# A change to a kernel

A Trainium2 kernel in raw Bass. Each change is traced through the code before it is run; then its result is given, and at the end why.

## The inputs

From the reference program:

~~~python
kernel_name = 'mk_seq_postln_d1_jaxref_r8_fb465f'
_drawn_inputs = setup_inputs
def setup_inputs(seed: int=0):
    np.random.seed(seed)
    _w = jnp.asarray
    def _L0_attn_setup():
        import jax, jax.numpy as jnp
        import numpy as np
        HEADS = 16
        DIM_HEAD = 64
        HEIGHT = 16
        KERNEL = 5
        DILATION = 1
        ALPHA = 32 ** 2
        def stable_softmax(t, axis=-1, alpha=ALPHA):
            t = t / alpha
            t = t - jax.lax.stop_gradient(jnp.max(t, axis=axis, keepdims=True))
            return jax.nn.softmax(t * alpha, axis=axis)
        key = jax.random.key(seed)
        ks = jax.random.split(key, 5)
        b, n, dim = (4, 4097, 128)
        inner = HEADS * DIM_HEAD
        x = jax.random.normal(ks[0], (b, n, dim), dtype=jnp.float32)
        w_qkv = jax.random.normal(ks[1], (dim, 3 * inner), dtype=jnp.float32) * dim ** (-0.5)
        w_out = jax.random.normal(ks[2], (inner, dim), dtype=jnp.float32) * inner ** (-0.5)
        b_out = jax.random.normal(ks[3], (dim,), dtype=jnp.float32) * 0.02
        w_th = jax.random.normal(ks[4], (HEADS, HEADS), dtype=jnp.float32) * HEADS ** (-0.5)
        return {'x': x, 'w_qkv': w_qkv, 'w_out': w_out, 'b_out': b_out, 'w_th': w_th}
    _L0_attn_in = _L0_attn_setup()
    def _L0_ffn_setup():
        import jax, jax.numpy as jnp
        import numpy as np
        EPS = 1e-08
        def _ternary_linear(x, w):
            alpha = jnp.mean(jnp.abs(w))
            w_t = jnp.sign(w) * (jnp.abs(w) > 0.5 * alpha).astype(w.dtype)
            w_q = w + jax.lax.stop_gradient(w_t - w)
            d = x.shape[-1]
            rms = jnp.sqrt(jnp.sum(x * x, axis=-1, keepdims=True)) / jnp.sqrt(jnp.asarray(d, x.dtype))
            x_norm = x / (rms + EPS)
            return jnp.einsum('bsd,fd->bsf', x_norm, w_q)
        key = jax.random.key(seed)
        k1, k2, k3 = jax.random.split(key, 3)
        d_model, d_ff = (128, 512)
        B, S = (4, 512)
        x = jax.random.normal(k1, (B, S, d_model), dtype=jnp.float32)
        w_up = jax.random.normal(k2, (d_ff, d_model), dtype=jnp.float32) * 0.02
        w_down = jax.random.normal(k3, (d_model, d_ff), dtype=jnp.float32) * 0.02
        return {'x': x, 'w_up': w_up, 'w_down': w_down}
    _L0_ffn_in = _L0_ffn_setup()
    _d = {'L0_attn_x': _L0_attn_in['x'], 'L0_attn_w_qkv': _L0_attn_in['w_qkv'], 'L0_attn_w_out': _L0_attn_in['w_out'], 'L0_attn_b_out': _L0_attn_in['b_out'], 'L0_attn_w_th': _L0_attn_in['w_th'], 'L0_ffn_w_up': _L0_ffn_in['w_up'], 'L0_ffn_w_down': _L0_ffn_in['w_down']}
    _x0 = _d['L0_attn_x']
    _d['L0_attn_x'] = jax.random.normal(jax.random.fold_in(jax.random.key(seed), 1), (2, 1024, 128), dtype=_x0.dtype)
    del _x0
    return _d
def setup_inputs(seed=0):
    import zlib
    import numpy as np
    out = dict(_drawn_inputs(seed))
    spreads = {}
    factors = {'L0_attn_b_out': 2.782}
    for name, (base, spread) in spreads.items():
        noise = np.random.default_rng([zlib.crc32(name.encode()), seed]).standard_normal(out[name].shape)
        drawn = base * np.exp(spread * noise) if base else spread * noise
        out[name] = jnp.asarray(drawn.astype(out[name].dtype))
    for name, factor in factors.items():
        out[name] = (out[name] * factor).astype(out[name].dtype)
    return out
~~~

## The kernel

This version passes the check below. Parts that the changes do not touch are left out, as marked.

~~~python
import concourse.bass as bass
from concourse import mybir
from contextlib import ExitStack
F32 = mybir.dt.float32
F32R = mybir.dt.float32r
BF16 = mybir.dt.bfloat16
ALU = mybir.AluOpType
ACT = mybir.ActivationFunctionType
AX = mybir.AxisListType
RADD = bass.bass_isa.ReduceOp.add
B, N, D = 2, 1024, 128
H, DH = 16, 64
INNER = H * DH
FF = 512
P = 128
BLK = 16
SEG = BLK + 1
WIN = 3 * SEG - 1
PITCH = 64
IL = 8
ITER_TOK = 512
ITERS = B * N // ITER_TOK
IBLK = ITER_TOK // BLK
CHUNK = 256
CBLK = CHUNK // BLK
CPAIR = CBLK // 2
STEP_BLK = 4
SLOTS = IBLK // STEP_BLK
TILES = 2 * STEP_BLK
NEG = -float(2.0 ** 100)
XCOLS = (IBLK + 2) * SEG
LEAD = 2 * BLK
XROWS = LEAD + ITER_TOK
SCALE = float(DH) ** -0.5
EPS_LN, EPS_RMS = 1e-5, 1e-8
TPI = ITER_TOK // P
NT = B * N // P
FT = FF // P
CONSTS = (-0.5, 0.5, -1.0, EPS_LN, EPS_RMS, 1.0 / FF)
MINUS_HALF, HALF, MINUS_ONE, C_EPS_LN, C_EPS_RMS, C_PER_FF = range(6)
def attention_ffn(nc, x, w_qkv, w_out, b_out, w_th, w_up, w_down, out, x_rows, bos_rows, pt_rows):
    ctx = ExitStack()
    with ctx:
        def sb(name, shape, dt=F32):
            return ctx.enter_context(nc.sbuf_tensor(name, shape, dt))
        def sem(name):
            return ctx.enter_context(nc.semaphore(name))
# ... lines 48 to 50 left out
        sel8 = sb("sel8", [P, IL])
        wth8 = sb("wth8", [P, H])
        kron = sb("kron", [P, P])
        zrow = sb("zrow", [LEAD, 2 * P])
        tsum = sb("tsum", [P, 8])
        v0T = sb("v0T", [P, 8 * B])
        consts = sb("consts", [P, len(CONSTS), TPI])
# ... lines 58 to 65 left out
        xq = sb("xq", [P, NT, P])
        with ExitStack() as queries:
            xTh = queries.enter_context(nc.sbuf_tensor("xTh", [P, B * N], F32R))
        attnT = sb("attnT", [P, B * N])
        xTl = sb("xTl", [P, B * N], F32R)
        xT17 = sb("xT17", [P, ITERS, IBLK + 2, SEG])
        xw = [sb(f"xw{i}", [P, CPAIR, 2, P], F32R) for i in range(2)]
        with ExitStack() as prep:
            def pb(name, shape, dt=F32):
                return prep.enter_context(nc.sbuf_tensor(name, shape, dt))
            wT = pb("wT", [P, 24, P])
            PT = pb("PT", [P, H, P])
# ... lines 78 to 80 left out
            R = pb("R", [P, H, P])
            w_ff = pb("w_ff", [P, 2, FF])
            tern = pb("tern", [P, 2, FF])
            xs = pb("xs", [P, NT, 2, P])
        with ExitStack() as attention:
            def ab(name, shape, dt=F32):
                return attention.enter_context(nc.sbuf_tensor(name, shape, dt))
# ... lines 88 to 91 left out
            AT = [ab(f"AT{i}", [P, 2, 512], F32R) for i in range(2)]
            Yb = [ab(f"Yb{i}", [P, CHUNK // IL, P]) for i in range(2)]
            E = [ab(f"E{i}", [P, TILES, PITCH]) for i in range(2)]
# ... lines 95 to 120 left out
        bank = [ctx.enter_context(nc.psum_tensor(f"bank{i}", [P, 512], F32)) for i in range(8)]
        S_BANK, Y_BANK, T_BANK, C_BANK, O_BANK = [0, 1], [2, 3], 4, [5, 6], 7
        s_xq = [sem(f"s_xq{i}") for i in range(2 * B)]
        s_wqkv = [sem(f"s_wqkv{c}") for c in range(3)]
        s_wout, s_small, s_wff = map(sem, ("s_wout", "s_small", "s_wff"))
        s_ident, s_pool, s_const, s_sel8, s_kron, s_zero = map(sem, (
            "s_ident", "s_pool", "s_const", "s_sel8", "s_kron", "s_zero"))
        s_fill, s_eva, s_evd = map(sem, ("s_fill", "s_evac_act", "s_evac_dve"))
        s_wop, s_xsh, s_xsl, s_pt, s_R = map(sem, ("s_wop", "s_xsh", "s_xsl", "s_pt", "s_R"))
        s_xrows = [sem(f"s_xrows{b}") for b in range(B)]
        s_asum, s_atot, s_thr, s_ternd, s_tern = map(sem, ("s_asum", "s_atot", "s_thr", "s_ternd", "s_tern"))
        s_mask, s_sel = sem("s_mask"), sem("s_sel")
        MASKS = 1 + 2 * 4 + 2
        s_win = [sem("s_win0"), sem("s_win1")]
        s_Y, s_Ye = sem("s_Y"), sem("s_Ye")
        s_S, s_max, s_sub, s_exp, s_sum, s_rec, s_norm = map(sem, (
            "s_S", "s_max", "s_sub", "s_exp", "s_sum", "s_rec", "s_norm"))
        s_T, s_ATh, s_ATl = map(sem, ("s_T", "s_ATh", "s_ATl"))
        s_C, s_CTh, s_CTl = map(sem, ("s_C", "s_CTh", "s_CTl"))
# ... lines 140 to 149 left out
        FILLS = ([("x", 0, 0, "AD")]
                 + [("w", i, (2, 3, 4, 5)[i], "ADAD"[i]) for i in range(4)]
                 + [("g", i, (6, 7, 0, 1)[i], "AD") for i in range(4)])
        BETWEEN = [[("x", 1, 4, "AD"), ("w", 4, 5, "A")],
                   [("w", 5, 6, "D"), ("p", 0, 4, "A"), ("p", 1, 5, "D")],
                   [("p", 2, 6, "A"), ("p", 3, 7, "D")],
                   [("x", 2, 4, "AD"), ("x", 3, 5, "AD")]]
        TAIL = ([("v0", 0, T_BANK, "D"), ("bos", 0, O_BANK, "D"), ("t", 0, 5, "A"), ("t", 1, 6, "D")]
                + [("m", i, O_BANK, "AD") for i in range(4)])
        LAG = 2
        IN_STEP = [TAIL[0:2], TAIL[2:4]] + [TAIL[4 + i:5 + i] for i in range(4)]
        ALLF = FILLS + sum(BETWEEN, []) + TAIL
        def fill_no(kind, i):
            return next(n for n, f in enumerate(ALLF) if f[:2] == (kind, i)) + 1
        def read_no(who, kind, i):
            return sum(who in f[3] for f in ALLF[:fill_no(kind, i)])
        def bank_free(eng, kind, i):
            n = fill_no(kind, i) - 1
            for before in reversed(ALLF[:n]):
                if before[2] == ALLF[n][2]:
                    if "A" in before[3]:
                        eng.wait_ge(s_eva, read_no("A", *before[:2]))
                    if "D" in before[3]:
                        eng.wait_ge(s_evd, read_no("D", *before[:2]))
                    return
        WDMAS = 2 * (3 + 1)
        XROW_DMAS = 1 + 2 * 2 + 1
        AHEAD_SUB = AHEAD_O = AHEAD_OE = 2
        AHEAD_S = AHEAD_HINV = AHEAD_DNE = 1
        AHEAD_C, AHEAD_CT, AHEAD_ATL = 9, 2 * (LAG + 1), LAG + 1
        AHEAD_T = AHEAD_ATH = AHEAD_NORM = LAG
        AHEAD_GELU = AHEAD_HT = AHEAD_HTL = AHEAD_SQ = AHEAD_BACK = 2
        AHEAD_OUT = AHEAD_Y2 = TPI + 1
        AHEAD_HRMS = 3
        STORES = 3
        AHEAD_STORE = 16 * STORES
        def since(I, j, d):
            return j >= d or I > 0
# ... lines 188 to 200 left out
        def f32(ap):
            return ap.bitcast(F32)
        block = ctx.enter_context(nc.Block())
        @block.sync
        def _(sp):
            def x_load(b):
                t0 = b * (NT // B)
                sp.dma_start(xq[:, t0:t0 + TPI, :], x[b, 1:1 + ITER_TOK, :].rearrange("(m p) c -> p m c", p=P)).then_inc(s_xq[2 * b], 16)
                if b == 0:
                    sp.dma_start(w_sb[1][:, :], w_qkv[:, INNER:2 * INNER]).then_inc(s_wqkv[1], 16)
                sp.dma_start(xq[:, t0 + TPI:t0 + 7, :], x[b, 1 + ITER_TOK:897, :].rearrange("(m p) c -> p m c", p=P)).then_inc(s_xq[2 * b + 1], 16)
                sp.dma_start(xq[0:127, t0 + 7, :], x[b, 897:1024, :]).then_inc(s_xq[2 * b + 1], 16)
            x_load(0)
            sp.dma_start(wo_sb[:, :, :], w_out.rearrange("(t p) n -> p t n", p=P)).then_inc(s_wout, 16)
            x_load(1)
            for k in range(IL):
                sp.dma_start(wth8[k:P:IL, :], w_th).then_inc(s_small, 16)
            sp.dma_start(b_sb[:, :], b_out.rearrange("(c o) -> c o", o=1)).then_inc(s_small, 16)
            for i in range(2):
                sp.dma_start(w_ff[:, i, :].rearrange("p (t d) -> p t d", t=FT) if i == 0 else w_ff[:, 1, :],
                             w_up.rearrange("(t p) d -> p t d", p=P) if i == 0 else w_down).then_inc(s_wff, 16)
            def rows_out(b):
                sp.dma_start(x_rows[2 * b, 0:LEAD, :], zrow[:, :]).then_inc(s_xrows[b], 16)
                for it in (2 * b, 2 * b + 1):
                    sp.dma_start(x_rows[it, LEAD:XROWS, :].rearrange("(m p) c -> p m c", p=P),
                                 xs[:, TPI * it:TPI * it + TPI, :, :].rearrange("p m s c -> p m (s c)")).then_inc(s_xrows[b], 16)
                    last = (b + 1) * (NT // B) - 1
                    sp.dma_start(bos_rows[it:it + 1, :], xs[127:128, last, :, :].rearrange("p s c -> p (s c)")).then_inc(s_xrows[b], 16)
                it = 2 * b + 1
                sp.dma_start(x_rows[it, 0:LEAD, :],
                             xs[P - LEAD:P, TPI * it - 1, :, :].rearrange("p s c -> p (s c)")).then_inc(s_xrows[b], 16)
            def window(I, par):
                for q in range(2):
                    for a in range(3):
                        m0, s0 = divmod(par * CHUNK + BLK * (q + a), 2 * BLK)
                        rows = x_rows.rearrange("i (m s) c -> i m s c", s=2 * BLK)
                        src = rows[I, m0:m0 + CPAIR, s0:s0 + BLK, :].rearrange("m r c -> r m c")
                        row = 64 * q + SEG * a
                        sp.dma_start(f32(xw[par][row:row + BLK, :, :, :]).rearrange("p m s c -> p m (s c)"),
                                     src).then_inc(s_win[par], 16)
                    row = 64 * q + BLK
                    sp.dma_start(f32(xw[par][row:row + SEG + 1:SEG, :, :, :]).rearrange("p m s c -> p m (s c)"),
                                 bos_rows[I, :].unsqueeze(0).unsqueeze(1).broadcast_to([2, CPAIR, 2 * P])).then_inc(s_win[par], 16)
            sp.wait_ge(s_zero, 1)
            sp.wait_ge(s_xsh, 1)
            sp.wait_ge(s_xsl, 1)
            rows_out(0)
            sp.wait_ge(s_eva, read_no("A", "p", 3))
            sp.wait_ge(s_evd, read_no("D", "p", 3))
            sp.dma_start(pt_rows.rearrange("g o c -> o g c"), PT[:, :, :]).then_inc(s_pt, 16)
            sp.wait_ge(s_xrows[0], 16 * XROW_DMAS)
            window(0, 0)
            window(0, 1)
            sp.wait_ge(s_pt, 16)
            sp.dma_start(R[:, :, :], pt_rows.rearrange("g (a b) c -> (g a) b c", a=IL)).then_inc(s_R, 16)
            sp.wait_ge(s_xsh, 2)
            sp.wait_ge(s_xsl, 2)
            rows_out(1)
            sp.wait_ge(s_xrows[1], 16 * XROW_DMAS)
            for I in range(1, ITERS):
                for par in range(2):
                    sp.wait_ge(s_C, AHEAD_C + 16 * I - 8 + 8 * par)
                    window(I, par)
            flat = out.rearrange("b n c -> (b n) c")
            sp.sem_inc(f_store, AHEAD_STORE)
            for b in range(B):
# ... lines 267 to 277 left out
        def _(pool):
            nc.gpsimd.memset(ident[:, :], 0.0).then_inc(s_pool, 1)
            pool.wait_ge(s_pool, 1)
            nc.gpsimd.affine_select(out=ident[:, :], in_=ident[:, :], compare_op=ALU.not_equal, fill=1.0,
                                    base=0, pattern=[[-1, P]], channel_multiplier=1).then_inc(s_ident, 1)
            nc.gpsimd.memset(zrow[:, :], 0.0).then_inc(s_zero, 1)
            nc.gpsimd.memset(xT17[:, 0:3:2, 0:2, 0:BLK], 0.0).then_inc(s_zero, 1)
            nc.gpsimd.memset(sel[:, :], 0.0).then_inc(s_const, 1)
            m = mask[:, :, :].rearrange("p v (r f q w) -> p v r f q w", r=2, f=2, q=2)
            nc.gpsimd.memset(mask[:, :, :], 0.0).then_inc(s_mask, 1)
            pool.wait_ge(s_mask, 1)
            n = 1
            for v in range(2):
# ... lines 291 to 297 left out
            for f in range(2):
                nc.gpsimd.memset(m[0:IL, 0, 0, f, :, 0:BLK], NEG)
                nc.gpsimd.memset(m[0:IL, 0, 0, f, 0, SEG:SEG + BLK], NEG).then_inc(s_mask, 1)
            for i in range(2):
                nc.gpsimd.memset(E[i][:, :, :], 0.0)
            for c, value in enumerate(CONSTS):
                nc.gpsimd.memset(consts[:, c, :], value)
            def x_low(b):
                t = slice(b * (NT // B), (b + 1) * (NT // B))
                pool.wait_ge(s_xsh, b + 1)
                nc.gpsimd.tensor_tensor(xs[:, t, 1, :], xq[:, t, :], xs[:, t, 0, :], ALU.subtract).then_inc(s_xsl, 1)
            pool.wait_ge(s_wout, 16)
            nc.gpsimd.tensor_copy(wo_p[:, :, :, :], wo_sb[:, :, :].rearrange("p t (b a) -> p t a b", a=IL)).then_inc(s_wop, 1)
            x_low(0)
            x_low(1)
            pool.wait_ge(s_asum, 2)
            nc.gpsimd.partition_all_reduce(tsum[:, 2:4], tsum[:, 0:2], P, RADD).then_inc(s_atot, 1)
            pool.sem_inc(s_norm, AHEAD_NORM)
            for I in range(ITERS):
                for j in range(SLOTS):
                    e = E[j % 2][:, :, 0:WIN]
                    pool.wait_ge(s_rec, SLOTS * I + j + 1)
                    nc.gpsimd.tensor_tensor(e, e, rc[j % 2][:, :].unsqueeze(2).broadcast_to([P, TILES, WIN]),
                                            ALU.mult).then_inc(s_norm, 1)
            tt = nc.gpsimd.tensor_tensor
            pool.sem_inc(f_hrms, AHEAD_HRMS)
            pool.sem_inc(f_hinv, AHEAD_HINV)
            def scale(g):
                pool.wait_ge(f_var, 4 * g + 4)
                tt(tiny[:, 0, :], mv[:, :, 1], consts[:, C_EPS_LN, :], ALU.add).then_inc(f_eps, 1)
                pool.wait_ge(f_eps, g + 1)
                tt(rstd[:, :], tiny[:, 0, :], consts[:, MINUS_HALF, :], ALU.pow).then_inc(f_rstd, 1)
            def up_scale(g):
# ... lines 331 to 364 left out
        def _(act):
            copy = lambda o, i, **k: nc.scalar.activation(o, i, ACT.Copy, **k)
            act.dma_start(w_sb[0][:, :], w_qkv[:, 0:INNER]).then_inc(s_wqkv[0], 16)
            for b in range(B):
                act.dma_start(xq[127:128, (b + 1) * (NT // B) - 1, :], x[b, 0:1, :]).then_inc(s_xq[2 * b + 1], 16)
            act.dma_start(w_sb[2][:, :], w_qkv[:, 2 * INNER:3 * INNER]).then_inc(s_wqkv[2], 16)
            def fills(fs):
                for kind, i, bk, who in fs:
                    if "A" not in who:
                        continue
                    act.wait_ge(s_fill, fill_no(kind, i))
                    if kind == "x":
                        copy(xTh[:, 512 * i:512 * (i + 1)], bank[bk][:, :]).then_inc(s_eva, 1)
                        if i % 2 == 1:
                            t = slice(i // 2 * (NT // B), (i // 2 + 1) * (NT // B))
                            copy(xs[:, t, 0, :].bitcast(F32R), xq[:, t, :]).then_inc(s_xsh, 1)
                    elif kind == "w":
                        copy(wT[:, 4 * i:4 * i + 4, :], bank[bk][:, :].rearrange("p (t c) -> p t c", t=4)).then_inc(s_eva, 1)
                    elif kind == "g":
                        hs = heads(i)
                        copy(Gh[:, hs[0]:hs[-1] + 1:2, :], bank[bk][:, :].rearrange("p (t c) -> p t c", t=4),
                             scale=SCALE).then_inc(s_eva, 1)
                    elif kind == "p":
                        hs = heads(i)
                        copy(PT[:, hs[0]:hs[-1] + 1:2, :], bank[bk][:, :].rearrange("p (t c) -> p t c", t=4)).then_inc(s_eva, 1)
                    elif kind == "m":
                        o = Mh[:, :, 32 * i:32 * i + 32].rearrange("p h (a b) -> p a h b", b=IL)
                        copy(o, bank[bk][:, :].rearrange("p (a h b) -> p a h b", a=4, b=IL)).then_inc(s_eva, 1)
                    elif kind == "t":
                        copy(wuT[:, :], bank[bk][:, :]).then_inc(s_eva, 1)
# ... lines 395 to 411 left out
            for I in range(ITERS):
                for j in range(SLOTS):
                    if j == 1 + LAG:
                        act.wait_ge(s_O, AHEAD_O + 2 * I - 1)
                    if j == 5 + LAG:
                        act.wait_ge(s_O, AHEAD_O + 2 * I)
                    if I == 0 and j == LAG:
                        for b in range(B):
                            act.wait_ge(s_xrows[b], 16 * XROW_DMAS)
                        act.wait_ge(s_pt, 16)
                    if since(I, j, LAG + 1):
                        ct_hi(j, 16 * I + 2 * (j - LAG - 1))
# ... lines 424 to 504 left out
        def _(dve):
# ... lines 506 to 508 left out
            def fills(fs):
                for kind, i, bk, who in fs:
                    if "D" not in who:
                        continue
                    dve.wait_ge(s_fill, fill_no(kind, i))
                    if kind == "x":
                        dve.wait_ge(s_eva, read_no("A", kind, i))
                        v.tensor_copy(xT17[:, i, 2:IBLK + 2, 0:BLK], bank[bk][:, :].rearrange("p (u s) -> p u s", s=BLK))
                        if i % 2 == 0:
                            v.tensor_copy(xT17[:, i + 1, 0:2, 0:BLK],
                                          bank[bk][:, 512 - LEAD:512].rearrange("p (u s) -> p u s", s=BLK))
                        else:
                            v.tensor_copy(xT17[:, i - 1:i + 1, :, BLK],
                                          bank[bk][:, 511:512].unsqueeze(2).broadcast_to([P, 2, IBLK + 2]))
                        o = slice(512 * i, 512 * (i + 1))
                        v.tensor_tensor(xTl[:, o], bank[bk][:, :], f32(xTh[:, o]), ALU.subtract).then_inc(s_evd, 1)
                    elif kind == "w":
                        v.tensor_copy(wT[:, 4 * i:4 * i + 4, :], bank[bk][:, :].rearrange("p (t c) -> p t c", t=4)).then_inc(s_evd, 1)
                    elif kind == "g":
                        hs = heads(i)
                        o = slice(hs[0], hs[-1] + 1, 2)
                        dve.wait_ge(s_eva, read_no("A", kind, i))
                        v.scalar_tensor_tensor(out=Gl[:, o, :], in0=bank[bk][:, :].rearrange("p (t c) -> p t c", t=4),
                                               scalar=SCALE, in1=f32(Gh[:, o, :]), op0=ALU.mult,
                                               op1=ALU.subtract).then_inc(s_evd, 1)
                    elif kind == "p":
                        hs = heads(i)
                        v.tensor_copy(PT[:, hs[0]:hs[-1] + 1:2, :], bank[bk][:, :].rearrange("p (t c) -> p t c", t=4)).then_inc(s_evd, 1)
                    elif kind == "m":
                        o = slice(32 * i, 32 * i + 32)
                        dve.wait_ge(s_eva, read_no("A", kind, i))
                        v.tensor_tensor(Ml[:, :, o].rearrange("p h (a b) -> p a h b", b=IL),
                                        bank[bk][:, :].rearrange("p (a h b) -> p a h b", a=4, b=IL),
                                        f32(Mh[:, :, o]).rearrange("p h (a b) -> p a h b", b=IL),
                                        ALU.subtract).then_inc(s_evd, 1)
                    elif kind == "t":
                        v.tensor_copy(wdT[:, :, :], bank[bk][:, :].rearrange("p (t c) -> p t c", t=4)).then_inc(s_evd, 1)
                    elif kind == "v0":
                        v.tensor_copy(v0T[:, :], bank[bk][:, 0:16]).then_inc(s_evd, 1)
                    elif kind == "bos":
                        v.tensor_copy(bosT[:, :], bank[bk][:, 0:B]).then_inc(s_evd, 1)
            fills(FILLS)
            dve.wait_ge(s_const, 1)
            v.tensor_copy(sel[0:IL, :].rearrange("p (h k) -> p h k", k=IL),
                          ident[0:IL, 0:IL].unsqueeze(1).broadcast_to([IL, H, IL])).then_inc(s_sel, 1)
            for fs in BETWEEN:
                fills(fs)
            dve.wait_ge(s_small, 16 * (IL + 1))
            dve.wait_ge(s_sel8, 1)
            v.tensor_tensor(kron[:, :].rearrange("p (h k) -> p h k", k=IL),
                            wth8[:, :].unsqueeze(2).broadcast_to([P, H, IL]),
                            sel8[:, :].unsqueeze(1).broadcast_to([P, H, IL]), ALU.mult).then_inc(s_kron, 1)
            dve.wait_ge(s_wff, 32)
            for k in range(2):
                v.tensor_reduce(tsum[:, k:k + 1], w_ff[:, k, :], AX.X, ALU.add, apply_absolute_value=True).then_inc(s_asum, 1)
            def ternary():
                dve.wait_ge(s_atot, 1)
                v.tensor_scalar(tsum[:, 4:6], tsum[:, 2:4], 1.0 / (FF * D), 0.5, ALU.mult, ALU.mult).then_inc(s_thr, 1)
                v.tensor_scalar(tsum[:, 6:8], tsum[:, 2:4], 1.0 / (FF * D), -0.5, ALU.mult, ALU.mult).then_inc(s_thr, 1)
                dve.wait_ge(s_thr, 2)
                for k in range(2):
                    v.tensor_scalar(tern[:, k, :], w_ff[:, k, :], tsum[:, 6 + k:7 + k], None, ALU.is_lt).then_inc(s_ternd, 1)
                dve.wait_ge(s_ternd, 2)
                for k in range(2):
                    v.scalar_tensor_tensor(out=w_ff[:, k, :], in0=w_ff[:, k, :], scalar=tsum[:, 4 + k:5 + k],
                                           in1=tern[:, k, :], op0=ALU.is_gt, op1=ALU.subtract).then_inc(s_tern, 1)
# ... lines 575 to 709 left out
        def _(pe):
# ... lines 711 to 720 left out
            def fills(fs):
                for kind, i, bk, who in fs:
                    bank_free(pe, kind, i)
                    bnk = bank[bk]
                    if kind in "gp" and i % 2 == 0:
                        even = bnk
                        continue
                    if kind == "x":
                        if i == 0:
                            pe.wait_ge(s_ident, 1)
                        pe.wait_ge(s_xq[i], 48 if i % 2 else 16)
                        for k in range(4):
                            ins = nc.tensor.transpose(bnk[:, P * k:P * k + P], xq[:, 4 * i + k, :], ident[:, :])
                    elif kind == "w":
                        pe.wait_ge(s_wqkv[i // 2], 16)
                        for k in range(4):
                            c = P * (4 * (i % 2) + k)
                            ins = nc.tensor.transpose(bnk[:, P * k:P * k + P], w_sb[i // 2][:, c:c + P], ident[:, :])
                    elif kind == "g":
                        if i == 1:
                            pe.wait_ge(s_eva, read_no("A", "w", 2))
                            pe.wait_ge(s_evd, read_no("D", "w", 3))
                        for k in range(4):
                            h, lo, hi = heads(i - 1)[k] // 2, slice(0, DH), slice(DH, P)
                            pair = mm(even[:, P * k:P * k + P], wT[lo, h, :], wT[lo, 8 + h, :], start=True, stop=True)
                            ins = mm(bnk[:, P * k:P * k + P], wT[hi, h, :], wT[hi, 8 + h, :], start=True, stop=True)
                        pair.then_inc(s_fill, 1)
                    elif kind == "p":
                        if i == 1:
                            pe.wait_ge(s_wop, 1)
                            pe.wait_ge(s_eva, read_no("A", "w", 4))
                            pe.wait_ge(s_evd, read_no("D", "w", 5))
                        for k in range(4):
                            h, lo, hi = heads(i - 1)[k] // 2, slice(0, DH), slice(DH, P)
                            pair = mm(even[:, P * k:P * k + P], wo_p[lo, h, :, :].rearrange("p a b -> p (a b)"),
                                      wT[lo, 16 + h, :], start=True, stop=True)
                            ins = mm(bnk[:, P * k:P * k + P], wo_p[hi, h, :, :].rearrange("p a b -> p (a b)"),
                                     wT[hi, 16 + h, :], start=True, stop=True)
                        pair.then_inc(s_fill, 1)
                    elif kind == "m":
                        if i == 0:
                            pe.wait_ge(s_R, 16)
                            pe.wait_ge(s_kron, 1)
                        for k in range(4):
                            ins = mm(bnk[:, P * k:P * k + P], R[:, 4 * i + k, :], kron[:, :], start=True, stop=True)
                    elif kind == "t":
                        pe.wait_ge(s_tern, 2)
                        for k in range(4):
                            ins = nc.tensor.transpose(bnk[:, P * k:P * k + P], w_ff[:, i, P * k:P * k + P], ident[:, :])
                    elif kind == "v0":
                        for k in range(8):
                            c = P * k
                            ins = mm(bnk[:, 2 * k:2 * k + 2], w_sb[2][:, c:c + P], xT17[:, 0:3:2, 0, BLK], start=True, stop=True)
                    elif kind == "bos":
                        pe.wait_ge(s_evd, read_no("D", "v0", 0))
                        for k in range(8):
                            ins = mm(bnk[:, 0:2], wo_sb[:, k, :], v0T[:, 2 * k:2 * k + 2], start=(k == 0), stop=(k == 7))
                    ins.then_inc(s_fill, 1)
            fills(FILLS)
            for b in range(8):
                if b % 4 == 0:
                    pe.wait_ge(s_eva, read_no("A", "g", 1 + b // 2))
                    pe.wait_ge(s_evd, read_no("D", "g", 1 + b // 2))
                if b >= 2:
                    pe.wait_ge(s_Ye, b - 1)
                y_part(b % 2, slice(0, CHUNK), 2 * b)
                if b % 2 == 1:
                    fills(BETWEEN[b // 2])
            pe.wait_ge(s_evd, read_no("D", "x", 3))
            pe.wait_ge(s_zero, 2)
            pe.wait_ge(s_mask, MASKS)
            pe.wait_ge(s_sel, 1)
# ... lines 793 to 823 left out
            for I in range(ITERS):
                for j in range(SLOTS):
                    k = j % 2
                    if since(I, j, LAG):
                        pe.wait_ge(s_ATl, AHEAD_ATL + SLOTS * I + j - LAG)
                        transposes(j, SLOTS * I + j + 1 - LAG)
                    pe.wait_ge(s_sub, AHEAD_SUB + SLOTS * I + j - 1)
                    if j % 4 == 0:
                        pe.wait_ge(s_Ye, 16 * I + 2 * j + 8)
# ... lines 833 to 854 left out
                    if j < len(IN_STEP):
                        if I < 1:
                            fills(IN_STEP[j])
                    if j == LAG:
                        pe.wait_ge(s_eva, read_no("A", "t", 0))
                        pe.wait_ge(s_evd, read_no("D", "t", 1))
                    if j == 4 + LAG:
                        pe.wait_ge(s_eva, read_no("A", "m", 3))
                        pe.wait_ge(s_evd, read_no("D", "m", 3))
                    if since(I, j, 4 + LAG):
                        n, p = divmod(j + 4 - LAG, 4)
# ... lines 866 to 869 left out
                    if since(I, j, LAG):
                        pe.wait_ge(s_ATl, AHEAD_ATL + SLOTS * I + j + 1 - LAG)
                        pe.wait_ge(s_CTl, AHEAD_CT + 16 * I + 2 * (j - LAG))
                        if (j - LAG) % 4 == 0:
                            pe.wait_ge(s_win[j // 4], 16 * WDMAS * (I + 1))
                        c_part(j)
            last = SLOTS * ITERS
            for j in range(LAG):
                pe.wait_ge(s_ATl, AHEAD_ATL + last + j - LAG)
                transposes(j, last + j + 1 - LAG)
                o_part(4 - LAG + j, 0)
# ... lines 881 to 952 left out
_INS = ["L0_attn_x", "L0_attn_w_qkv", "L0_attn_w_out", "L0_attn_b_out", "L0_attn_w_th", "L0_ffn_w_up", "L0_ffn_w_down"]
def kernel(**inputs):
# ... lines 955 to 958 left out
    arrays, args = {}, []
    for name in _INS:
        a = np.ascontiguousarray(inputs[name])
        arrays[f"in_{name}"] = a
        args.append(nc.dram_tensor(f"in_{name}", a.shape, mybir.dt.from_np(a.dtype), kind="ExternalInput").ap())
    out = nc.dram_tensor("out", (B, N, D), F32, kind="ExternalOutput").ap()
    x_rows = nc.dram_tensor("x_rows", (ITERS, XROWS, 2 * D), F32, kind="Internal").ap()
    bos_rows = nc.dram_tensor("bos_rows", (ITERS, 2 * D), F32, kind="Internal").ap()
    pt_rows = nc.dram_tensor("pt_rows", (H, P, P), F32, kind="Internal").ap()
    attention_ffn(nc, *args, out, x_rows, bos_rows, pt_rows)
    r = run_bass_kernel_spmd(nc, [arrays], core_ids=[0])
    return r.results[0]["out"]
~~~

## The check

Each version is built for the chip and then run in the instruction-level simulator with its race detector on. The run must end, and the outputs must be finite and agree with the reference within bounds. A version can fail by a data race, a semaphore race, a deadlock, NaN or inf, wrong values, a read of memory that it has not written, or a refusal by the build. The simulator fills memory that was never written with NaN and refuses most reads of bytes that still belong to an earlier tile.

## Change 1, to the kernel above

~~~diff
--- before.py
+++ after.py
@@ -38,7 +38,7 @@
 FT = FF // P
 CONSTS = (-0.5, 0.5, -1.0, EPS_LN, EPS_RMS, 1.0 / FF)
 MINUS_HALF, HALF, MINUS_ONE, C_EPS_LN, C_EPS_RMS, C_PER_FF = range(6)
-def attention_ffn(nc, x, w_qkv, w_out, b_out, w_th, w_up, w_down, out, x_rows, bos_rows, pt_rows):
+def attention_ffn(nc, x, w_qkv, w_out, b_out, w_th, w_up, w_down, out, pt_rows):
     ctx = ExitStack()
     with ctx:
         def sb(name, shape, dt=F32):
@@ -51,7 +51,9 @@
         sel8 = sb("sel8", [P, IL])
         wth8 = sb("wth8", [P, H])
         kron = sb("kron", [P, P])
-        zrow = sb("zrow", [LEAD, 2 * P])
+        zrow = sb("zrow", [LEAD, P])
+        ones = sb("ones", [P, P])
+        x0T = sb("x0T", [P, B])
         tsum = sb("tsum", [P, 8])
         v0T = sb("v0T", [P, 8 * B])
         consts = sb("consts", [P, len(CONSTS), TPI])
@@ -70,6 +72,7 @@
         xTl = sb("xTl", [P, B * N], F32R)
         xT17 = sb("xT17", [P, ITERS, IBLK + 2, SEG])
         xw = [sb(f"xw{i}", [P, CPAIR, 2, P], F32R) for i in range(2)]
+        raw = sb("raw", [P, CPAIR, P])
         with ExitStack() as prep:
             def pb(name, shape, dt=F32):
                 return prep.enter_context(nc.sbuf_tensor(name, shape, dt))
@@ -81,7 +84,6 @@
             R = pb("R", [P, H, P])
             w_ff = pb("w_ff", [P, 2, FF])
             tern = pb("tern", [P, 2, FF])
-            xs = pb("xs", [P, NT, 2, P])
         with ExitStack() as attention:
             def ab(name, shape, dt=F32):
                 return attention.enter_context(nc.sbuf_tensor(name, shape, dt))
@@ -126,12 +128,11 @@
         s_ident, s_pool, s_const, s_sel8, s_kron, s_zero = map(sem, (
             "s_ident", "s_pool", "s_const", "s_sel8", "s_kron", "s_zero"))
         s_fill, s_eva, s_evd = map(sem, ("s_fill", "s_evac_act", "s_evac_dve"))
-        s_wop, s_xsh, s_xsl, s_pt, s_R = map(sem, ("s_wop", "s_xsh", "s_xsl", "s_pt", "s_R"))
-        s_xrows = [sem(f"s_xrows{b}") for b in range(B)]
-        s_asum, s_atot, s_thr, s_ternd, s_tern = map(sem, ("s_asum", "s_atot", "s_thr", "s_ternd", "s_tern"))
+        s_wop, s_x0T, s_raw0, s_pt, s_R = map(sem, ("s_wop", "s_x0T", "s_raw0", "s_pt", "s_R"))
+        s_asum, s_thr, s_ternd, s_tern = map(sem, ("s_asum", "s_thr", "s_ternd", "s_tern"))
         s_mask, s_sel = sem("s_mask"), sem("s_sel")
         MASKS = 1 + 2 * 4 + 2
-        s_win = [sem("s_win0"), sem("s_win1")]
+        s_raw, s_xwh, s_xwl, s_ones = map(sem, ("s_raw", "s_xw_high", "s_xw_low", "s_ones"))
         s_Y, s_Ye = sem("s_Y"), sem("s_Ye")
         s_S, s_max, s_sub, s_exp, s_sum, s_rec, s_norm = map(sem, (
             "s_S", "s_max", "s_sub", "s_exp", "s_sum", "s_rec", "s_norm"))
@@ -151,14 +152,18 @@
                  + [("w", i, (2, 3, 4, 5)[i], "ADAD"[i]) for i in range(4)]
                  + [("g", i, (6, 7, 0, 1)[i], "AD") for i in range(4)])
         BETWEEN = [[("x", 1, 4, "AD"), ("w", 4, 5, "A")],
-                   [("w", 5, 6, "D"), ("p", 0, 4, "A"), ("p", 1, 5, "D")],
-                   [("p", 2, 6, "A"), ("p", 3, 7, "D")],
-                   [("x", 2, 4, "AD"), ("x", 3, 5, "AD")]]
-        TAIL = ([("v0", 0, T_BANK, "D"), ("bos", 0, O_BANK, "D"), ("t", 0, 5, "A"), ("t", 1, 6, "D")]
-                + [("m", i, O_BANK, "AD") for i in range(4)])
+                   [("w", 5, 6, "D")],
+                   [("p", 0, 7, "A"), ("p", 1, 1, "D")],
+                   [("p", 2, 4, "A"), ("p", 3, 5, "D")]]
+        IN_STEP = [[("a", 0, 6, "D"), ("v0", 0, 7, "D")],
+                   [("bos", 0, 6, "D"), ("x", 2, 5, "AD"), ("x", 3, 7, "AD")],
+                   [], [], [], []]
+        T_STEP, M_STEPS = 1, (2, 3, 4, 5)
+        IN_STEP[T_STEP] += [("t", 0, 4, "A"), ("t", 1, 6, "D")]
+        for i, j in enumerate(M_STEPS):
+            IN_STEP[j].append(("m", i, 7, "AD"))
         LAG = 2
-        IN_STEP = [TAIL[0:2], TAIL[2:4]] + [TAIL[4 + i:5 + i] for i in range(4)]
-        ALLF = FILLS + sum(BETWEEN, []) + TAIL
+        ALLF = FILLS + sum(BETWEEN, []) + sum(IN_STEP, [])
         def fill_no(kind, i):
             return next(n for n, f in enumerate(ALLF) if f[:2] == (kind, i)) + 1
         def read_no(who, kind, i):
@@ -172,8 +177,17 @@
                     if "D" in before[3]:
                         eng.wait_ge(s_evd, read_no("D", *before[:2]))
                     return
-        WDMAS = 2 * (3 + 1)
-        XROW_DMAS = 1 + 2 * 2 + 1
+        def pieces(I, par):
+            n = 0
+            for q in range(2):
+                for a in range(3):
+                    d = q + a - 2
+                    s0 = 1 + (I % 2) * ITER_TOK + par * CHUNK + BLK * d
+                    n += 2 if s0 < 1 or s0 + CHUNK > N else 1
+            n += (I % 2 and par) + 2 * (I % 2 == 0 and par == 0)
+            return n
+        def landed(I, par):
+            return 16 * sum(pieces(*divmod(c, 2)) for c in range(2 * I + par + 1))
         AHEAD_SUB = AHEAD_O = AHEAD_OE = 2
         AHEAD_S = AHEAD_HINV = AHEAD_DNE = 1
         AHEAD_C, AHEAD_CT, AHEAD_ATL = 9, 2 * (LAG + 1), LAG + 1
@@ -213,54 +227,48 @@
             x_load(0)
             sp.dma_start(wo_sb[:, :, :], w_out.rearrange("(t p) n -> p t n", p=P)).then_inc(s_wout, 16)
             x_load(1)
-            for k in range(IL):
-                sp.dma_start(wth8[k:P:IL, :], w_th).then_inc(s_small, 16)
+            sp.dma_start(wth8[:, :], w_th.unsqueeze(1).broadcast_to([H, IL, H])).then_inc(s_small, 16)
             sp.dma_start(b_sb[:, :], b_out.rearrange("(c o) -> c o", o=1)).then_inc(s_small, 16)
             for i in range(2):
                 sp.dma_start(w_ff[:, i, :].rearrange("p (t d) -> p t d", t=FT) if i == 0 else w_ff[:, 1, :],
                              w_up.rearrange("(t p) d -> p t d", p=P) if i == 0 else w_down).then_inc(s_wff, 16)
-            def rows_out(b):
-                sp.dma_start(x_rows[2 * b, 0:LEAD, :], zrow[:, :]).then_inc(s_xrows[b], 16)
-                for it in (2 * b, 2 * b + 1):
-                    sp.dma_start(x_rows[it, LEAD:XROWS, :].rearrange("(m p) c -> p m c", p=P),
-                                 xs[:, TPI * it:TPI * it + TPI, :, :].rearrange("p m s c -> p m (s c)")).then_inc(s_xrows[b], 16)
-                    last = (b + 1) * (NT // B) - 1
-                    sp.dma_start(bos_rows[it:it + 1, :], xs[127:128, last, :, :].rearrange("p s c -> p (s c)")).then_inc(s_xrows[b], 16)
-                it = 2 * b + 1
-                sp.dma_start(x_rows[it, 0:LEAD, :],
-                             xs[P - LEAD:P, TPI * it - 1, :, :].rearrange("p s c -> p (s c)")).then_inc(s_xrows[b], 16)
             def window(I, par):
+                b = I // 2
                 for q in range(2):
                     for a in range(3):
-                        m0, s0 = divmod(par * CHUNK + BLK * (q + a), 2 * BLK)
-                        rows = x_rows.rearrange("i (m s) c -> i m s c", s=2 * BLK)
-                        src = rows[I, m0:m0 + CPAIR, s0:s0 + BLK, :].rearrange("m r c -> r m c")
-                        row = 64 * q + SEG * a
-                        sp.dma_start(f32(xw[par][row:row + BLK, :, :, :]).rearrange("p m s c -> p m (s c)"),
-                                     src).then_inc(s_win[par], 16)
-                    row = 64 * q + BLK
-                    sp.dma_start(f32(xw[par][row:row + SEG + 1:SEG, :, :, :]).rearrange("p m s c -> p m (s c)"),
-                                 bos_rows[I, :].unsqueeze(0).unsqueeze(1).broadcast_to([2, CPAIR, 2 * P])).then_inc(s_win[par], 16)
+                        s0 = 1 + (I % 2) * ITER_TOK + par * CHUNK + BLK * (q + a - 2)
+                        own = slice(64 * q + SEG * a, 64 * q + SEG * a + BLK)
+                        if s0 < 1:
+                            sp.dma_start(raw[own, 0, :], zrow[0:BLK, :]).then_inc(s_raw, 16)
+                            first, last = 1, CPAIR
+                        elif s0 + CHUNK > N:
+                            rest = min(BLK, N - s0 - (CPAIR - 1) * 2 * BLK)
+                            tail = s0 + (CPAIR - 1) * 2 * BLK
+                            sp.dma_start(raw[own.start:own.start + rest, CPAIR - 1, :], x[b, tail:tail + rest, :]).then_inc(s_raw, 16)
+                            if rest < BLK:
+                                sp.dma_start(raw[own.stop - 1:own.stop, CPAIR - 1, :], x[b, 0:1, :]).then_inc(s_raw, 16)
+                            first, last = 0, CPAIR - 1
+                        else:
+                            first, last = 0, CPAIR
+                        src = x[b, s0 + 2 * BLK * first:s0 + 2 * BLK * last, :].rearrange("(m s) c -> s m c", s=2 * BLK)
+                        sp.dma_start(raw[own, first:last, :], src[0:BLK]).then_inc(s_raw, 16)
+                    if I % 2 == 0 and par == 0:
+                        row = 64 * q + BLK
+                        sp.dma_start(raw[row:row + SEG + 1:SEG, :, :],
+                                     x[b, 0, :].unsqueeze(0).unsqueeze(1).broadcast_to([2, CPAIR, P])).then_inc(s_raw, 16)
             sp.wait_ge(s_zero, 1)
-            sp.wait_ge(s_xsh, 1)
-            sp.wait_ge(s_xsl, 1)
-            rows_out(0)
-            sp.wait_ge(s_eva, read_no("A", "p", 3))
+            sp.wait_ge(s_raw0, 1)
+            window(0, 0)
+            sp.wait_ge(s_eva, read_no("A", "p", 2))
             sp.wait_ge(s_evd, read_no("D", "p", 3))
             sp.dma_start(pt_rows.rearrange("g o c -> o g c"), PT[:, :, :]).then_inc(s_pt, 16)
-            sp.wait_ge(s_xrows[0], 16 * XROW_DMAS)
-            window(0, 0)
-            window(0, 1)
             sp.wait_ge(s_pt, 16)
             sp.dma_start(R[:, :, :], pt_rows.rearrange("g (a b) c -> (g a) b c", a=IL)).then_inc(s_R, 16)
-            sp.wait_ge(s_xsh, 2)
-            sp.wait_ge(s_xsl, 2)
-            rows_out(1)
-            sp.wait_ge(s_xrows[1], 16 * XROW_DMAS)
-            for I in range(1, ITERS):
+            for I in range(ITERS):
                 for par in range(2):
-                    sp.wait_ge(s_C, AHEAD_C + 16 * I - 8 + 8 * par)
-                    window(I, par)
+                    if I > 0 or par > 0:
+                        sp.wait_ge(s_xwl, 2 * I + par)
+                        window(I, par)
             flat = out.rearrange("b n c -> (b n) c")
             sp.sem_inc(f_store, AHEAD_STORE)
             for b in range(B):
@@ -281,8 +289,10 @@
             nc.gpsimd.affine_select(out=ident[:, :], in_=ident[:, :], compare_op=ALU.not_equal, fill=1.0,
                                     base=0, pattern=[[-1, P]], channel_multiplier=1).then_inc(s_ident, 1)
             nc.gpsimd.memset(zrow[:, :], 0.0).then_inc(s_zero, 1)
+            nc.gpsimd.memset(raw[:, :, :], 0.0).then_inc(s_raw0, 1)
             nc.gpsimd.memset(xT17[:, 0:3:2, 0:2, 0:BLK], 0.0).then_inc(s_zero, 1)
             nc.gpsimd.memset(sel[:, :], 0.0).then_inc(s_const, 1)
+            nc.gpsimd.memset(ones[:, :], 1.0).then_inc(s_ones, 1)
             m = mask[:, :, :].rearrange("p v (r f q w) -> p v r f q w", r=2, f=2, q=2)
             nc.gpsimd.memset(mask[:, :, :], 0.0).then_inc(s_mask, 1)
             pool.wait_ge(s_mask, 1)
@@ -302,16 +312,22 @@
                 nc.gpsimd.memset(E[i][:, :, :], 0.0)
             for c, value in enumerate(CONSTS):
                 nc.gpsimd.memset(consts[:, c, :], value)
-            def x_low(b):
-                t = slice(b * (NT // B), (b + 1) * (NT // B))
-                pool.wait_ge(s_xsh, b + 1)
-                nc.gpsimd.tensor_tensor(xs[:, t, 1, :], xq[:, t, :], xs[:, t, 0, :], ALU.subtract).then_inc(s_xsl, 1)
+            used = slice(0, 64 + WIN)
+            def rows_high(I, par):
+                n = 2 * I + par
+                pool.wait_ge(s_raw, landed(I, par))
+                if n >= 2:
+                    pool.wait_ge(s_C, AHEAD_C + 8 * (n - 1))
+                nc.gpsimd.tensor_copy(xw[par][used, :, 0, :], raw[used, :, :]).then_inc(s_xwh, 1)
+            def rows_low(I, par):
+                n = 2 * I + par
+                pool.wait_ge(s_xwh, n + 1)
+                nc.gpsimd.tensor_tensor(xw[par][used, :, 1, :], raw[used, :, :], f32(xw[par][used, :, 0, :]),
+                                        ALU.subtract).then_inc(s_xwl, 1)
             pool.wait_ge(s_wout, 16)
             nc.gpsimd.tensor_copy(wo_p[:, :, :, :], wo_sb[:, :, :].rearrange("p t (b a) -> p t a b", a=IL)).then_inc(s_wop, 1)
-            x_low(0)
-            x_low(1)
-            pool.wait_ge(s_asum, 2)
-            nc.gpsimd.partition_all_reduce(tsum[:, 2:4], tsum[:, 0:2], P, RADD).then_inc(s_atot, 1)
+            rows_high(0, 0)
+            rows_low(0, 0)
             pool.sem_inc(s_norm, AHEAD_NORM)
             for I in range(ITERS):
                 for j in range(SLOTS):
@@ -319,6 +335,11 @@
                     pool.wait_ge(s_rec, SLOTS * I + j + 1)
                     nc.gpsimd.tensor_tensor(e, e, rc[j % 2][:, :].unsqueeze(2).broadcast_to([P, TILES, WIN]),
                                             ALU.mult).then_inc(s_norm, 1)
+                    ahead = 2 * I + (j + 4) // 4
+                    if j % 4 == 3 and ahead < 2 * ITERS:
+                        rows_high(*divmod(ahead, 2))
+                    if j % 4 == 0 and ahead - 1 > 0:
+                        rows_low(*divmod(ahead - 1, 2))
             tt = nc.gpsimd.tensor_tensor
             pool.sem_inc(f_hrms, AHEAD_HRMS)
             pool.sem_inc(f_hinv, AHEAD_HINV)
@@ -368,6 +389,8 @@
             for b in range(B):
                 act.dma_start(xq[127:128, (b + 1) * (NT // B) - 1, :], x[b, 0:1, :]).then_inc(s_xq[2 * b + 1], 16)
             act.dma_start(w_sb[2][:, :], w_qkv[:, 2 * INNER:3 * INNER]).then_inc(s_wqkv[2], 16)
+            for b in range(B):
+                act.dma_start(x0T[:, b:b + 1], x[b, 0, :].unsqueeze(1)).then_inc(s_x0T, 16)
             def fills(fs):
                 for kind, i, bk, who in fs:
                     if "A" not in who:
@@ -375,9 +398,6 @@
                     act.wait_ge(s_fill, fill_no(kind, i))
                     if kind == "x":
                         copy(xTh[:, 512 * i:512 * (i + 1)], bank[bk][:, :]).then_inc(s_eva, 1)
-                        if i % 2 == 1:
-                            t = slice(i // 2 * (NT // B), (i // 2 + 1) * (NT // B))
-                            copy(xs[:, t, 0, :].bitcast(F32R), xq[:, t, :]).then_inc(s_xsh, 1)
                     elif kind == "w":
                         copy(wT[:, 4 * i:4 * i + 4, :], bank[bk][:, :].rearrange("p (t c) -> p t c", t=4)).then_inc(s_eva, 1)
                     elif kind == "g":
@@ -415,9 +435,7 @@
                         act.wait_ge(s_O, AHEAD_O + 2 * I - 1)
                     if j == 5 + LAG:
                         act.wait_ge(s_O, AHEAD_O + 2 * I)
-                    if I == 0 and j == LAG:
-                        for b in range(B):
-                            act.wait_ge(s_xrows[b], 16 * XROW_DMAS)
+                    if I == 0 and j == LAG + 1:
                         act.wait_ge(s_pt, 16)
                     if since(I, j, LAG + 1):
                         ct_hi(j, 16 * I + 2 * (j - LAG - 1))
@@ -543,6 +561,11 @@
                                         ALU.subtract).then_inc(s_evd, 1)
                     elif kind == "t":
                         v.tensor_copy(wdT[:, :, :], bank[bk][:, :].rearrange("p (t c) -> p t c", t=4)).then_inc(s_evd, 1)
+                    elif kind == "a":
+                        v.tensor_scalar(tsum[:, 4:6], bank[bk][:, 0:2], 1.0 / (FF * D), 0.5, ALU.mult, ALU.mult).then_inc(s_thr, 1)
+                        v.tensor_scalar(tsum[:, 6:8], bank[bk][:, 0:2], 1.0 / (FF * D), -0.5, ALU.mult, ALU.mult).then_inc(s_thr, 1)
+                        dve.wait_ge(s_thr, 2)
+                        dve.sem_inc(s_evd, 1)
                     elif kind == "v0":
                         v.tensor_copy(v0T[:, :], bank[bk][:, 0:16]).then_inc(s_evd, 1)
                     elif kind == "bos":
@@ -553,7 +576,7 @@
                           ident[0:IL, 0:IL].unsqueeze(1).broadcast_to([IL, H, IL])).then_inc(s_sel, 1)
             for fs in BETWEEN:
                 fills(fs)
-            dve.wait_ge(s_small, 16 * (IL + 1))
+            dve.wait_ge(s_small, 32)
             dve.wait_ge(s_sel8, 1)
             v.tensor_tensor(kron[:, :].rearrange("p (h k) -> p h k", k=IL),
                             wth8[:, :].unsqueeze(2).broadcast_to([P, H, IL]),
@@ -562,10 +585,6 @@
             for k in range(2):
                 v.tensor_reduce(tsum[:, k:k + 1], w_ff[:, k, :], AX.X, ALU.add, apply_absolute_value=True).then_inc(s_asum, 1)
             def ternary():
-                dve.wait_ge(s_atot, 1)
-                v.tensor_scalar(tsum[:, 4:6], tsum[:, 2:4], 1.0 / (FF * D), 0.5, ALU.mult, ALU.mult).then_inc(s_thr, 1)
-                v.tensor_scalar(tsum[:, 6:8], tsum[:, 2:4], 1.0 / (FF * D), -0.5, ALU.mult, ALU.mult).then_inc(s_thr, 1)
-                dve.wait_ge(s_thr, 2)
                 for k in range(2):
                     v.tensor_scalar(tern[:, k, :], w_ff[:, k, :], tsum[:, 6 + k:7 + k], None, ALU.is_lt).then_inc(s_ternd, 1)
                 dve.wait_ge(s_ternd, 2)
@@ -767,14 +786,23 @@
                         pe.wait_ge(s_tern, 2)
                         for k in range(4):
                             ins = nc.tensor.transpose(bnk[:, P * k:P * k + P], w_ff[:, i, P * k:P * k + P], ident[:, :])
+                    elif kind == "a":
+                        pe.wait_ge(s_asum, 2)
+                        pe.wait_ge(s_ones, 1)
+                        ins = mm(bnk[:, 0:2], ones[:, :], tsum[:, 0:2], start=True, stop=True)
                     elif kind == "v0":
+                        pe.wait_ge(s_x0T, 16 * B)
                         for k in range(8):
-                            c = P * k
-                            ins = mm(bnk[:, 2 * k:2 * k + 2], w_sb[2][:, c:c + P], xT17[:, 0:3:2, 0, BLK], start=True, stop=True)
+                            for lo in (0, 64):
+                                c = P * k + lo
+                                ins = mm(bnk[lo:lo + 64, 2 * k:2 * k + 2], w_sb[2][:, c:c + 64], x0T[:, :],
+                                         start=True, stop=True)
                     elif kind == "bos":
                         pe.wait_ge(s_evd, read_no("D", "v0", 0))
                         for k in range(8):
-                            ins = mm(bnk[:, 0:2], wo_sb[:, k, :], v0T[:, 2 * k:2 * k + 2], start=(k == 0), stop=(k == 7))
+                            for lo in (0, 64):
+                                ins = mm(bnk[lo:lo + 64, 0:2], wo_sb[:, k, lo:lo + 64], v0T[:, 2 * k:2 * k + 2],
+                                         start=(k == 0), stop=(k == 7), skip_group_check=True)
                     ins.then_inc(s_fill, 1)
             fills(FILLS)
             for b in range(8):
@@ -786,7 +814,7 @@
                 y_part(b % 2, slice(0, CHUNK), 2 * b)
                 if b % 2 == 1:
                     fills(BETWEEN[b // 2])
-            pe.wait_ge(s_evd, read_no("D", "x", 3))
+            pe.wait_ge(s_evd, read_no("D", "x", 1))
             pe.wait_ge(s_zero, 2)
             pe.wait_ge(s_mask, MASKS)
             pe.wait_ge(s_sel, 1)
@@ -871,7 +899,7 @@
                         pe.wait_ge(s_ATl, AHEAD_ATL + SLOTS * I + j + 1 - LAG)
                         pe.wait_ge(s_CTl, AHEAD_CT + 16 * I + 2 * (j - LAG))
                         if (j - LAG) % 4 == 0:
-                            pe.wait_ge(s_win[j // 4], 16 * WDMAS * (I + 1))
+                            pe.wait_ge(s_xwl, (SLOTS * I + j - LAG) // 4 + 1)
                         c_part(j)
             last = SLOTS * ITERS
             for j in range(LAG):
@@ -962,9 +990,7 @@
         arrays[f"in_{name}"] = a
         args.append(nc.dram_tensor(f"in_{name}", a.shape, mybir.dt.from_np(a.dtype), kind="ExternalInput").ap())
     out = nc.dram_tensor("out", (B, N, D), F32, kind="ExternalOutput").ap()
-    x_rows = nc.dram_tensor("x_rows", (ITERS, XROWS, 2 * D), F32, kind="Internal").ap()
-    bos_rows = nc.dram_tensor("bos_rows", (ITERS, 2 * D), F32, kind="Internal").ap()
     pt_rows = nc.dram_tensor("pt_rows", (H, P, P), F32, kind="Internal").ap()
-    attention_ffn(nc, *args, out, x_rows, bos_rows, pt_rows)
+    attention_ffn(nc, *args, out, pt_rows)
     r = run_bass_kernel_spmd(nc, [arrays], core_ids=[0])
     return r.results[0]["out"]
~~~

### Trace

1. The diff in order.
   - Signature and tail: `x_rows` and `bos_rows` go.
   - Buffers: `zrow` narrows to [32,128]; `ones`, `x0T` and `raw` [P,8,128] are new; `xs` leaves the end of `prep`.
   - Semaphores: `s_xsh`, `s_xsl`, `s_xrows`, `s_atot` and `s_win` go; `s_x0T`, `s_raw0`, `s_raw`, `s_xwh`, `s_xwl` and `s_ones` come.
   - Fill lists: p0/p1 move to banks 7/1, p2/p3 to 4/5. Step 0 has a (6) and v0 (7). Step 1 has bos (6), x2 (5), x3 (7), t0 (4) and t1 (6). Steps 2 to 5 have m0 to m3 (7).
   - `pieces`, `landed`: DMA counts.
   - SP: one `wth8` DMA, and `window` loads `raw` from `x`.
   - Pool: memsets of `raw` and `ones`, then `rows_high` and `rows_low`.
   - ACT: `x0T` loads, no `xs` copy, `s_pt` wait at j = 3.
   - DVE: kind "a", `s_small` 32, `ternary` loses its thresholds.
   - PE: kind "a", split v0 and bos, wait on x1 instead of x3, `s_xwl` before `c_part`.

2. Storage. `xs` was last in `prep`, so the other `prep` offsets stay relative to each other. `raw` adds 4096 bytes per partition ahead of both overlays and shifts both alike. The full total cannot be formed, since other allocations are left out.

3. Does `landed` match `window`? For I=0, par=0, d is -2,-1,0,-1,0,1. Three starts are below 1 and issue 2 DMAs each, three issue 1, and two bos DMAs follow: 11. `pieces` gives 6+3+2 = 11. For I=0, par=1, both give 6. For I=1, par=1 the starts for d=0 are 769 and 769+256 > 1024: tail 993, rest 16, two DMAs. For d=1 the start is 785: tail 1009, rest 15, so three DMAs. `pieces` gives 2 plus `(I % 2 and par)`, which is 1. The counts agree.

4. Are the source rows in range? For d=-2 at I=0, s0=-31, and `first = 1` makes the slice start at row 1. For d=1 at the end, the main slice is 785 to 1009, 7 groups of 32. The last own row takes `x[b, 0:1, :]`, as `xq[127]` did in the earlier layout. Rows 50 to 63 of `raw` hold the memset zeros, and the wait on `s_raw0` precedes the DMAs.

5. Reuse of `raw` and `xw`. `sp.wait_ge(s_xwl, 2 * I + par)` holds window n until low part n-1 has read `raw`, so the cumulative `s_raw` has only one window in flight. `rows_high` waits `AHEAD_C + 8 * (n - 1)`, equal to the removed SP value `AHEAD_C + 16 * I - 8 + 8 * par`. For n=2 that is 17, eight real increments past the 9, window 0 consumed. This closes.

6. Can Pool block PE? `rows_high(0,1)` runs after slot 3's norm, and `rows_low(0,1)` after slot 4's. PE asks for `s_xwl` 2 at j=6, where its transposes concern slot 4. `rows_high(1,0)` follows slot 7 and needs slots 0 to 3 of C, issued by PE at steps 2 to 5. The last pair is ahead=7 at I=3, j=3 and 4. No cycle appears.

7. p1 now sits in bank 1, a score bank. Slot 1's scores are taken to be written at j=1 (those lines are left out, but the `s_sub` count fits). Is DVE's read of p1 done? Fill "a" at j=0 makes PE wait `pe.wait_ge(s_asum, 2)`, and DVE raises that only after all of `BETWEEN`. DVE is strict FIFO by the Trainium skill's TensorE page, so the read is finished. Score slot 0 uses bank 0, whose g2 was waited for at b=4.

8. Weakened wait on x3. Iteration 0 uses x0 and x1. x2 and x3 are awaited by PE through `read_no("D", "t", 1)` and `read_no("A", "t", 0)` at j=2, both after x3 in the list. Banks 5 and 6 of C first serve `c_part` at j=2, after those waits. Bank 7 serves `o_part` after the m3 waits. All three hold.

9. Bank 4 is `T_BANK`, and t0 fills it at step 1 with `("t", 0, 4, "A")`. The next writer is `transposes` at j=2. The order in the PE step is: `if since(I, j, LAG)`, then `pe.wait_ge(s_ATl, AHEAD_ATL + SLOTS * I + j - LAG)`, then `transposes(j, ...)`; only later in the same step `if j == LAG: pe.wait_ge(s_eva, read_no("A", "t", 0))`. At I=0, j=2 the first wait is for 3, presumably met by the start value `LAG + 1`. So the wait that covers ACT's copy of t0 into `wuT` stands after the transposes.

10. Does another edge cover it? `transposes` is left out; its count 1 points to a wait on slot 0's norm. That needs `s_rec` for slot 0, hence slot 0's exponentials. Slot 0's exp would naturally precede ACT's step-1 fills. The t1 fill waits only for bos in bank 6, and DVE's t1 waits only for `s_fill`. No printed wait carries ACT's t0 read to PE before j=2. In the old list T_BANK held v0, read by DVE, and bos waited for exactly that read in step 0, so `transposes` needed no extra wait then. The PSUM page says TensorE writing a bank × quadrant while ScalarE reads it is a collision. ACT's loop order is left out, so an edge through it remains possible.

11. Threshold path. "a" sums `tsum[:, 0:2]` over partitions with `ones`, giving every partition the total, as the all-reduce did. `dve.wait_ge(s_thr, 2)` precedes `dve.sem_inc(s_evd, 1)`, so the bank count is honest. `ternary` must now follow DVE's "a" fill; its call is left out.

12. Split bos: two groups in one bank, at partitions 0 to 63 and 64 to 127, different quadrants, which the PSUM page calls independent. `x0T` is loaded by two DMAs and awaited at 32. The `wth8` DMA pairs [128,16] with [16,8,16], equal in elements; whether the builder accepts unequal shapes is not shown.

13. The ACT wait on `s_pt` slides to j=3. `ct_hi` then needs `c_part` from PE step 2, which follows m0's `s_R`, itself after `s_pt`. Whether `AT` overlaps `PT` depends on left-out lines.

14. Weighing. The window pipeline, the piece counts and the other moved banks hold. The standing fault is bank 4: the t0 read by ACT against the slot 0 transposes by PE, with the covering wait placed after the write. A data race is forecast, with doubt for the unseen ACT order; `ternary`'s place and the DMA shape are lesser risks.

Verdict before the run: it fails with a data race (chance of passing: 40 in 100).

### Result

The version failed with a data race.

~~~text
PsumBankConflict: PSUM bank conflict (core 0): PE WRITE(bank4) and the earlier Activation READ(bank4) both use PSUM bank 4, partitions 0-31, and nothing orders them: the earlier instruction is Activation instruction #34 and engine PE is only synchronized with Activation instructions through #30.
Prior Instruction I-494 : ACT Activation wait:S[s_fill]>=22 out=[dt.float32r@wuT_set:[[512, 128], [1, 512]]] in=[dt.float32@bank4_set:[[512, 128], [1, 512]], 0, 1, 0] func=ActivationFunctionType.Copy  update:S[s_evac_act]++1
Current Instruction I-2188 :  PE Matmult wait:S[s_norm]>=3 out=[dt.float32@bank4_set:[[512, 128], [16, 16], [1, 8]]] in=[dt.float32@ident_set:[[128, 128], [1, 128]], dt.float32@E0_set:[[512, 128], [1, 128]]] start_tensor_calc=True stop_tensor_calc=True is_transpose=True tile_size=(128, 128) tile_position=(0, 0) 
~~~

## Trying a fix

Steps 9 and 10 found this fault: Activation instruction #34 is `t0`'s copy into `wuT` (fill 22, bank 4), and the PE write waiting for `s_norm` 3 is slot 0's transposes, ordered only through #30. The repair moves the existing `s_eva` wait ahead of them.

~~~diff
--- before.py
+++ after.py
@@ -854,4 +854,6 @@
                     k = j % 2
                     if since(I, j, LAG):
+                        if j == LAG:
+                            pe.wait_ge(s_eva, read_no("A", "t", 0))
                         pe.wait_ge(s_ATl, AHEAD_ATL + SLOTS * I + j - LAG)
                         transposes(j, SLOTS * I + j + 1 - LAG)
@@ -885,5 +887,4 @@
                             fills(IN_STEP[j])
                     if j == LAG:
-                        pe.wait_ge(s_eva, read_no("A", "t", 0))
                         pe.wait_ge(s_evd, read_no("D", "t", 1))
                     if j == 4 + LAG:
~~~

The wait for `t0`'s read now precedes the first transposes and still covers banks 5 and 7 later in the step. A deadlock is unlikely: the message lists the copy as the prior instruction, so it ran before any step 2 transpose. No count or space changes. Left open are faults later in the run, such as the moved `s_pt` wait or the window pipeline, which this stop may have hidden. Chance of passing: 80 in 100.

The patched version passed the check.

The pass confirms that ordering `transposes` after ACT's copy of `t0` cures the race without a deadlock in the simulator; the patched version was not run on a chip. The patch moves one wait and adds none; whatever PE issues in step 2 between the new place and the old one now also stands behind that copy. DVE's `t1` wait rightly stays later, since bank 6 is first reused by `c_part`. The check reported no other fault in the patched version.

## Why change 1 failed

The rule is in the Trainium skill's PSUM page: accesses by two engines to one bank and quadrant must be ordered. Before the change `t0` and `t1` used banks 5 and 6, first reused by `c_part` after the waits under `if j == LAG`, so the late place of those waits did no harm. Bank 4's next writer after `t0`'s fill, `transposes`, stands before them.

On a chip an overlap raises `PSUM_COLLISION` and corrupts the read; a transpose landing first would spoil `wuT`.

The trace in hindsight. Steps 9 and 10 decided it, with the right cause, bank, reader and writer. Step 10 is false in "The t1 fill waits only for bos in bank 6": kind "t" also runs `pe.wait_ge(s_tern, 2)`; that wait already stands before `t0`'s fill, so it cannot carry ACT's read of `t0`, and the finding stands. The message bears out step 10's guess at the unseen `transposes` (slot 0's norm) and denies an edge through the left-out ACT order. The simulator pass of the patched version settles for the check step 12's DMA shapes, step 11's left-out `ternary` call and step 13's `AT` and `PT` doubt. Step 7 assumed the score lines. Step 6's "ahead=7" is true at j=3 only: at j=4 `ahead` is 8, and `rows_low` takes window `ahead - 1`, which is 7, so its conclusion stands.

To carry over. When a fill is moved into a PSUM bank that a loop also writes, find that bank's next writer in the first trip and check that some wait, direct or through another engine, orders that writer after the fill's last read; a wait that comes after the writer in the same trip does not.
